# A change to a kernel

A Trainium2 kernel in raw Bass. Each change is traced through the code before it is run; then its result is given, and at the end why.

## The inputs

From the reference program:

~~~python
kernel_name = 'mk_seq_postln_d2_jaxref_r4_8a5948'
~~~

The reference program's inputs, by name, type and shape:

~~~text
L0_attn_x: float32 [4, 1024, 256]
L0_attn_Wq: float32 [256, 256]
L0_attn_Wk: float32 [256, 256]
L0_attn_Wv: float32 [256, 512]
L0_attn_Wg: float32 [256, 512]
L0_attn_Wgk1: float32 [256, 16]
L0_attn_Wgk2: float32 [16, 256]
L0_attn_bgk2: float32 [256]
L0_attn_Wo: float32 [512, 256]
L0_attn_rms_w: float32 [128]
L0_ffn_ln_gamma: float32 [256]
L0_ffn_ln_beta: float32 [256]
L0_ffn_router_w: float32 [8, 256]
L0_ffn_gate_up_w: float32 [8, 1536, 256]
L0_ffn_down_w: float32 [8, 256, 768]
L0_ffn_shared_gate_up_w: float32 [512, 256]
L0_ffn_shared_down_w: float32 [256, 256]
L1_attn_Wq: float32 [512, 256]
L1_attn_bq: float32 [512]
L1_attn_Wk: float32 [512, 256]
L1_attn_bk: float32 [512]
L1_attn_Wv: float32 [256, 256]
L1_attn_bv: float32 [256]
L1_attn_Wo: float32 [256, 256]
L1_attn_bo: float32 [256]
L1_attn_head_norm_w: float32 [16, 16]
L1_attn_lq1: float32 [16, 16]
L1_attn_lk1: float32 [16, 16]
L1_attn_lq2: float32 [16, 16]
L1_attn_lk2: float32 [16, 16]
L1_ffn_Wr: float32 [256, 8]
L1_ffn_Wi: float32 [8, 256, 256]
L1_ffn_Wo: float32 [8, 256, 256]
~~~

## The kernel

This version passes the check below. Parts that the changes do not touch are left out, as marked.

~~~python
from collections import namedtuple
from contextlib import ExitStack
import numpy as np
import concourse.bass as bass
from concourse import mybir
F32 = mybir.dt.float32
BF16 = mybir.dt.bfloat16
F32R = mybir.dt.float32r
I32 = mybir.dt.int32
U32 = mybir.dt.uint32
NT = 71
ALU = mybir.AluOpType
ACT = mybir.ActivationFunctionType
AX = mybir.AxisListType.X
HALF = (0, 1)
# ... lines 16 to 38 left out
def rows(x):
# ... lines 40 to 51 left out
    return e.activation(dst, tmp, ACT.Exp, scale=-0.5)
# ... lines 53 to 58 left out
def gla(nc, A, K, PS, D, own):
    ctx = ExitStack()
    S = GLA(K.banks[0])
    sb = lambda n, s, d=F32: ctx.enter_context(nc.sbuf_tensor(n, s, d))
# ... lines 63 to 86 left out
    ST8 = sb("S", [128, 2, 2, 4, 128])
# ... lines 88 to 98 left out
    def sp(e):
        for d, n in ((K.EPS, "c_eps"), (K.IDN, "c_idn"), (K.IREV, "c_irev"), (W1, "wgk1")):
            e.dma_start(d[:], A[n]).then_inc(S.g_ld_first, 16)
        e.dma_start(XTS[0][:].rearrange("p k b s -> p (k b) s"), A["xt"][0]).then_inc(S.g_xt0, 16)
        e.dma_start(W2[:], A["wgk2"]).then_inc(S.g_ld_first, 16)
        for n in "qkvg":
            e.dma_start(raw[n], A[f"w{n}0"]).then_inc(S.g_ld_w, 16)
        for d, n in ((TRI, "c_tri"), (MSK, "c_msk"), (RMS, "rms"), (WO, "wo0")):
            e.dma_start(d[:], A[n]).then_inc(S.g_ld_tri, 16)
        e.dma_start(XTS[1][:].rearrange("p k b s -> p (k b) s"), A["xt"][1]).then_inc(S.g_xt1, 16)
        for t in HALF:
            e.dma_start(XS[t][:], x_in[:, :, t, :]).then_inc(xs_ld[t], 16)
        for d, n in ((GAM, "gam"), (BET, "bet"), (RW, "rw")):
            e.dma_start(d[:], A[n]).then_inc(S.g_ld_out, 16)
# ... lines 113 to 116 left out
        for t in range(9):
            if t < 6:
                e.wait_ge(S.xlo, t + 1)
                e.wait_ge(S.pe_x1, t + 1)
                e.dma_start(XTS[t % 2][:].rearrange("p k b s -> p (k b) s"), A["xt"][t + 2]).then_inc(xt_ld[t % 2], 16)
# ... lines 122 to 129 left out
    def pool(e):
        for d, z in ((XG, 1.0), (QG, 0.0), (KZ, 0.0), (AT, 0.0), (ST8, 0.0), (NALL, 0.0)):
            e.memset(d[:], z).then_inc(S.g_cleared, 1)
        for t in range(9):
            u = t - 1
            if t < 8:
                for h in HALF:
# ... lines 137 to 141 left out
                    e.tensor_tensor(KG[:, h, :].rearrange("p (c s) -> p c s", s=64), KD[:, h, :].rearrange("p (c s) -> p c s", s=64),
                                    lastc, ALU.mult).then_inc(S.kg, 1)
                for b in QUAD:
# ... lines 145 to 147 left out
                    e.tensor_tensor(SG[:, b, :], SG[:, b, :], RMS[:], ALU.mult).then_inc(S.sg, 1)
            if t > 0:
# ... lines 150 to 154 left out
                e.tensor_tensor(nav[:, :, u, :], nav[:, :, u, :], BET[:].unsqueeze(1).to_broadcast([128, 4, 256]), ALU.add).then_inc(S.nr, 1)
    def act(e):
        def explog():
            e.preload_act_table_set("natural_log_exp_and_others")
        for t in range(9):
            u = t - 1
            bank = turned[t]
            if t == 0:
                e.wait_ge(S.g_xt0, 16)
                e.activation(XTH[:], XTS[0][:], ACT.Copy).then_inc(S.xhi, 1)
                e.wait_ge(S.g_ld_w, 64)
                for n in "qkvg":
                    e.activation(WH[n][0][:], raw[n], ACT.Copy).then_inc(S.whi, 1)
            if t < 8:
# ... lines 169 to 173 left out
                e.activation(XG[0:16, :], PS[0:16, bank[0], :], ACT.Copy).then_inc(S.xg, 1)
                explog()
                for p in HALF:
                    kb, c = bank[5 + p], slice(512 * p, 512 * p + 512)
# ... lines 178 to 187 left out
                for b in QUAD:
# ... lines 189 to 191 left out
                    e.activation(V[:, b, :], PS[:, bank[(7, 0, 5, 6)[b]], :], ACT.Copy).then_inc(S.vv, 1)
            if t > 0:
                for b in QUAD:
# ... lines 195 to 199 left out
                    e.activation(YT[:, 4 * b:4 * b + 4, :], PS[:, bank[(7, 0, 5, 6)[b]], :].rearrange("p (h s) -> p h s", h=4), ACT.Copy).then_inc(S.yt, 1)
            if t < 8:
                for h in HALF:
                    kb = bank[(7, 0)[h]]
# ... lines 204 to 207 left out
                    e.activation(EP[:, h, :], PS[:, kb, :], ACT.Exp).then_inc(S.ep, 1)
                    if t > 0:
                        e.wait_ge(S.kd, 2 * t)
                    e.activation(EM[:, h, :], PS[:, kb, :], ACT.Exp, scale=-1.0).then_inc(S.em, 1)
# ... lines 212 to 225 left out
            if t < 8:
# ... lines 227 to 232 left out
                if t < 7:
                    e.wait_ge(xt_ld[(t + 1) % 2], nth(t + 1))
                    e.wait_ge(S.pe_g, 4 * t + 4)
                    e.activation(XTH[:], XTS[(t + 1) % 2][:], ACT.Copy).then_inc(S.xhi, 1)
# ... lines 237 to 250 left out
    def dve(e):
        ln_free = [0]
        for t in range(9):
# ... lines 254 to 256 left out
            if t == 0:
                e.wait_ge(S.xhi, 1)
                e.tensor_tensor(XTL[:], XTS[0][:], XTH[:].bitcast(F32), ALU.subtract).then_inc(S.xlo, 1)
                for i, n in enumerate("qkvg"):
                    e.wait_ge(S.whi, i + 1)
                    e.tensor_tensor(WH[n][1][:], raw[n], WH[n][0][:].bitcast(F32), ALU.subtract).then_inc(S.wlo, 1)
            if t < 8:
                for p in HALF:
# ... lines 265 to 268 left out
                    e.scalar_tensor_tensor(out=GG[:, c], in0=PS[:, bank[5 + p], :], scalar=0.0, in1=GA[:, c],
                                           op0=ALU.min, op1=ALU.subtract).then_inc(S.gg, 1)
                for h in HALF:
# ... lines 272 to 287 left out
                    e.tensor_tensor(KD[:, h, :], PS[:, bank[3 + h], :], EM[:, h, :], ALU.mult).then_inc(S.kd, 1)
# ... lines 289 to 317 left out
            if t < 7:
                e.wait_ge(S.xhi, t + 2)
                e.tensor_tensor(XTL[:], XTS[(t + 1) % 2][:], XTH[:].bitcast(F32), ALU.subtract).then_inc(S.xlo, 1)
# ... lines 321 to 325 left out
            def turn_out():
                for k in HALF:
# ... lines 328 to 330 left out
                    e.tensor_copy(NTT[:, k], rows(PS[:, bank[1 + k], :])).then_inc(S.ntt, 1)
            if t < 8:
                for c in HALF:
                    if c == 1 and t > 0:
                        turn_out()
                    for h in HALF:
                        for b in QUAD:
# ... lines 338 to 344 left out
                            e.scalar_tensor_tensor(out=ST8[:, 1 - c, h, b, :], in0=ST8[:, c, h, b, :], scalar=ecol,
                                                   in1=PS[:, bank[5 + h], 128 * b:128 * b + 128], op0=ALU.mult, op1=ALU.add).then_inc(S.ss, 1)
# ... lines 347 to 577 left out
def moe(nc, A, K, PS, D, own, before):
    ctx = ExitStack()
    S = MOE(K.banks[1])
    sb = lambda n, s, d=F32: ctx.enter_context(nc.sbuf_tensor(n, s, d))
# ... lines 582 to 611 left out
    def sp(e):
        leave(e, K, before)
        for d, n in ((SLT, "c_slt"), (CNT, "c_cnt")):
            e.dma_start(d[:], A[n]).then_inc(S.m_ld_cnt, 16)
        for d, n in ((SGU, "sgu"), (SDN, "sdn")):
            e.dma_start(d, A[n]).then_inc(S.m_ld_shared, 16)
        def expert(x, c0=0, c1=4608):
            e.dma_start(WALL[:, 4608 * x + c0:4608 * x + c1], A["we"][x][:, c0:c1]).then_inc(S.m_ld_we, 16)
# ... lines 620 to 665 left out
    def act(e):
        leave(e, K, before)
        def turned(t):
            for k in HALF:
# ... lines 670 to 672 left out
                e.activation(SNT[:, k, :], PS[:, k, :], ACT.Copy).then_inc(S.snt, 1)
# ... lines 674 to 691 left out
        for s in range(NT + 1):
            if s > 0:
# ... lines 694 to 697 left out
                e.activation(HB[:, 768:1536], PS[:, b0:b0 + 2, :].rearrange("p k s -> p (k s)")[:, 0:768], ACT.Copy).then_inc(S.ht, 1)
# ... lines 699 to 704 left out
    def dve(e):
        leave(e, K, before)
        v = Vector(e, own.dve)
        def hidden(t):
            for f in HALF:
# ... lines 710 to 713 left out
                e.tensor_tensor(SHS[:, f, :], PS[:, 3 + 2 * f, :], SU, ALU.mult).then_inc(S.shs, 1)
        def added(t):
            for p in HALF:
                kb = (7, 0)[p] if t == 0 else 6 + p
                e.wait_ge(S.pe_sdn, 2 * t + p + 1)
                e.wait_ge(xr_ld[t % 2], nth(t))
                e.tensor_tensor(XR[t % 2][:, 2 * p:2 * p + 2, :], XR[t % 2][:, 2 * p:2 * p + 2, :],
                                PS[:, kb, :].rearrange("p (b d) -> p b d", b=2), ALU.add).then_inc(S.sxa, 1)
        v.red(C.M1[:], K.LGA[:], ALU.max)
        v.wait()
        e.tensor_tensor(C.LG[:], K.LGA[:], UP8(C.M1[:]), ALU.subtract).then_inc(S.lgs, 1)
# ... lines 725 to 727 left out
        e.tensor_tensor(C.R1[:], C.M2[:], C.M1[:], ALU.subtract).then_inc(S.gap, 1)
# ... lines 729 to 736 left out
        for x in range(8):
            n = own.dve.on(e.tensor_tensor_scan(INC[:, :, x], ONE[:, 0:32], TOT[:, :, x], 0.0, ALU.mult, ALU.add))
# ... lines 739 to 741 left out
        v.put(e.tensor_tensor(C32, INC[:, 31, :].unsqueeze(2).to_broadcast([128, 8, 32]), CNT[:, 0:32].unsqueeze(1).to_broadcast([128, 8, 32]), ALU.is_gt))
        v.red(TL[:], C32, ALU.add)
        v.wait()
        v.put(e.tensor_tensor_scan(IT[:], ONE[:, 0:8], TL[:], 0.0, ALU.mult, ALU.add))
        v.tt(BT[:], IT[:], TL[:], ALU.subtract)
        v.tt(POS, INC[:], TOT, ALU.subtract)
# ... lines 748 to 750 left out
        v.put(e.scalar_tensor_tensor(out=POS, in0=BT[:].unsqueeze(1).to_broadcast([128, 32, 8]), scalar=128.0, in1=POS, op0=ALU.mult, op1=ALU.add))
        for k, oh in enumerate((C.OH, C.LG)):
            v.tt(C.T8[:], oh[:], POS, ALU.mult)
# ... lines 754 to 757 left out
        v.tt(CT, IT[:].unsqueeze(1).to_broadcast([128, 72, 8]), CNT[:, 32:104].unsqueeze(2).to_broadcast([128, 72, 8]), ALU.is_le)
        v.red(TE[:], CT, ALU.add)
        v.wait()
        v.put(e.tensor_scalar(TE[:], TE[:], 7.0, 4608.0, ALU.min, ALU.mult))
# ... lines 762 to 767 left out
        v.tt(GT[1][:], C.R1[:], GT[0][:], ALU.mult)
# ... lines 769 to 779 left out
        for s in range(NT + 1):
            if s < NT:
# ... lines 782 to 787 left out
                e.tensor_tensor(HI, gu[:, 768:1536], SI[:], ALU.mult).then_inc(S.hh, 1)
# ... lines 789 to 795 left out
    def pe(e):
# ... lines 797 to 799 left out
        def turn(t):
            for k in HALF:
                if t > 0:
                    e.wait_ge(S.snt, 2 * t - 1 + k)
                if t == 2 and k == 0:
                    e.wait_ge(S.sxa, 2)
                for b in QUAD:
                    a = e.transpose(PS[:, k, 128 * b:128 * b + 128], nav[:, b, t, 128 * k:128 * k + 128], idn[:])
                a.then_inc(S.pe_snt, 1)
# ... lines 809 to 820 left out
        def down(t):
            e.wait_ge(S.shs, 2 * t + 2)
            for p in HALF:
                kb = (7, 0)[p] if t == 0 else 6 + p
# ... lines 825 to 833 left out
                for j in HALF:
                    b = 2 * p + j
                    for f in HALF:
                        a = e.matmul(PS[:, kb, 256 * j:256 * j + 256], SHS[:, f, 128 * b:128 * b + 128], SDN[:, f, :], start=f == 0, stop=f == 1)
                a.then_inc(S.pe_sdn, 1)
        turn(0)
        up(0)
        turn(1)
# ... lines 842 to 848 left out
        for t in range(1, 8):
            if t < 7:
                turn(t + 1)
# ... lines 852 to 908 left out
def feed(n):
    if n < 6:
        g, i = 0, n
    else:
        g, i = (n - 6) // 7 + 1, (n - 6) % 7
        if g == 8:
            return "turn", 7, 0
        if i == 2:
            return "turn", g - 1, 0
        i -= i > 2
    return ("sum", g, i) if i < 4 else (("root", "norm")[i - 4], g, 0)
def rope(nc, A, K, PS, D, own, before):
    ctx = ExitStack()
    S = ROPE(K.banks[0])
    sb = lambda n, s, d=F32: ctx.enter_context(nc.sbuf_tensor(n, s, d))
# ... lines 924 to 950 left out
    def sp(e):
# ... lines 952 to 955 left out
        for i in HALF:
            e.dma_start(WW[i], A["wqk"][i]).then_inc(S.r_ld_ww, 16)
            e.dma_start(BQK[i], A["bqk_all"][i]).then_inc(S.r_ld_ww, 16)
        for d, n in ((WV1, "wv1"), (BV, "bv"), (BB, "bqk"), (CS[0], "c_cs")):
            e.dma_start(d[:], A[n]).then_inc(S.r_ld_v, 16)
# ... lines 961 to 983 left out
    def pool(e):
# ... lines 985 to 1000 left out
        for i in range(32):
            z = TT[i % NP]
            for h, op in ((0, ALU.subtract), (1, ALU.add)):
# ... lines 1004 to 1007 left out
    def act(e):
        leave(e, K, before)
        def bring(n):
            what, g, _ = feed(n)
# ... lines 1012 to 1014 left out
            if what == "turn":
                c = slice(512 * g, 512 * g + 512)
                for k in HALF:
                    e.wait_ge(S.pe_rx, 2 * g + k + 1)
                    e.activation(XH[:, k, c], PS[:, 6 + k, :], ACT.Copy).then_inc(S.r_xhi, 1)
        def high(i):
# ... lines 1021 to 1023 left out
            e.activation(PP[i % NP][:, 0, :, :], TT[i % NP][:, 0:2, :], ACT.Copy).then_inc(S.r_hi, 1)
# ... lines 1025 to 1033 left out
        for i in HALF:
            e.activation(WWH[i][:], WW[i], ACT.Copy).then_inc(S.r_wwhi, 1)
        e.wait_ge(S.r_mxw, 4)
        n = own.act.on(e.activation(RW[:], MW[:], ACT.Ln, scale=256.0))
        e.wait_ge(own.act.sem, n)
        e.activation(RW[:], RW[:], ACT.Exp, scale=0.5).then_inc(S.r_rtw, 1)
# ... lines 1040 to 1043 left out
        e.activation(CS[1][:], CS[0][:], ACT.Copy, scale=CQ[:, 1:2]).then_inc(S.r_cs, 1)
        e.wait_ge(S.r_cs, 1)
        e.activation(CS[0][:], CS[0][:], ACT.Copy, scale=CQ[:, 0:1]).then_inc(S.r_cs, 1)
        e.activation(WVH[:], WV1[:], ACT.Copy).then_inc(S.r_vhi, 1)
# ... lines 1048 to 1053 left out
    def dve(e):
        leave(e, K, before)
        def bring(n):
            what, g, i = feed(n)
            xs = [X[:, 4 * g + j, :] for j in range(4)]
            if what == "sum":
                t = 4 * g + i
                for k in HALF:
# ... lines 1062 to 1070 left out
                    e.scalar_tensor_tensor(out=X[:, t, :], in0=YG[z][:], scalar=GT[k][:, t:t + 1],
                                           in1=(XL[g % 2][:, i, :], X[:, t, :])[k], op0=ALU.mult, op1=ALU.add).then_inc(S.r_cmb, 1)
# ... lines 1073 to 1078 left out
            if what == "turn":
                c = slice(512 * g, 512 * g + 512)
                for k in HALF:
                    e.wait_ge(S.r_xhi, 2 * g + k + 1)
                    e.tensor_tensor(XO[:, k, c], PS[:, 6 + k, :], XH[:, k, c].bitcast(F32), ALU.subtract).then_inc(S.r_xlo, 1)
        def split_weights(i):
            e.wait_ge(S.r_wwhi, i + 1)
            e.tensor_tensor(WWL[i][:], WW[i], WWH[i][:].bitcast(F32), ALU.subtract).then_inc(S.r_wwlo, 1)
        def low(i):
            e.wait_ge(S.r_hi, i + 1)
            e.tensor_tensor(PP[i % NP][:, 1, :, :], TT[i % NP][:, 0:2, :], PP[i % NP][:, 0, :, :], ALU.subtract).then_inc(S.r_lo, 1)
# ... lines 1090 to 1104 left out
        e.scalar_tensor_tensor(out=K.SCL[:], in0=BD[:, 0:1], scalar=0.25 * 2.0 / LARGEST / LARGEST, in1=BD[:, 1:2], op0=ALU.mult, op1=ALU.mult)
        e.wait_ge(own.dve.sem, n)
        e.tensor_scalar(CQ[:], CQ[:], LARGEST / 2.0 ** 0.5, None, ALU.mult).then_inc(S.r_cq, 1)
# ... lines 1108 to 1110 left out
        e.tensor_tensor(WVL[:], WV1[:], WVH[:].bitcast(F32), ALU.subtract).then_inc(S.r_vlo, 1)
# ... lines 1112 to 1115 left out
        for i in range(32):
            b, qi, c, hf = place(i)
            ka = 2 * (i % 3)
            for h in HALF:
                for o, f in ((0, h), (1, 1 - h)):
# ... lines 1121 to 1124 left out
                    a = e.scalar_tensor_tensor(out=TT[i % NP][:, 2 * o + h, :], in0=PS[:, ka + o, :], scalar=BB[:, qi, 2 * c + o:2 * c + o + 1],
                                               in1=CS[qi][:, f, 512 * hf:512 * hf + 512], op0=ALU.add, op1=ALU.mult)
# ... lines 1127 to 1131 left out
            if i % 4 == 3:
                j = i // 4
                for h in HALF:
# ... lines 1135 to 1139 left out
                    e.tensor_tensor(
                        VS[hf][:, 2 * h:2 * h + 2, 0:272].rearrange("p i (h d) -> p i h d", d=17)[:, :, :, 0:16],
                        PS[:, 6 + h, :].rearrange("p (i h d) -> p i h d", i=2, d=16),
                        BV[:].rearrange("p (h d) -> p h d", d=16).unsqueeze(1).to_broadcast([128, 2, 16, 16]), ALU.add).then_inc(S.r_val, 1)
        low(31)
    def pe(e):
        leave(e, K, before)
        idn = K.IDN
        def bring(n):
            what, g, _ = feed(n)
            if what == "turn":
# ... lines 1151 to 1209 left out
ATT = group("""a_ld_m a_ld_w a_ld_lq a_qk0 a_qk1 a_qk2 a_qk3 a_row0 a_row1 a_row2 a_row3 a_vp0 a_vp1
    pe_mx mx mxc pe_nm mhi mlow pe_sc ex sel pe_av ot0 ot1 pe_hd ohs rcp nlr hd oa sq1 sq2 ms rt osc1 osc2 pe_pj pj pe_op op mv4 rs4 xd
    ones_k lam1 lam2 lamx nlam hnw bo idb mr""")
LAG = 2
MAXUNIT = 2.0 ** 15
def attention(nc, A, K, PS, D, own, before, keep):
    ctx = ExitStack()
    S = ATT(K.banks[1])
    s4 = lambda n, s, d=F32: keep.enter_context(nc.sbuf_tensor(n, s, d))
# ... lines 1219 to 1225 stand in the diff
    NM = [s4(f"NM{i}", [128, 2, 2, 2, 8]) for i in range(2)]
    MP = [s4(f"MP{i}", [32, 2, 128], F16) for i in range(2)]
    OT = s4("OT", [128, 1024])
    OA = [s4(f"OA{i}", [128, 8, 256]) for i in range(2)]
    OB = s4("OB", [128, 8, 256])
    RC = s4("RC", [128, 8, 2, 2])
    OH = [s4(f"OH{i}", [128, 8, 2, 2, 17]) for i in range(2)]
    O1, O2 = s4("O1", [128, 8, 2, 16]), s4("O2", [128, 8, 2, 16])
    MS, ML = s4("MS", [128, 128]), s4("ML", [128, 128])
    QS = [sb(f"QS{i}", [128, 2, 1024], F16) for i in range(4)]
# ... lines 1236 to 1241 stand in the diff
    ctx.close()
    qk_ld = (S.a_qk0, S.a_qk1, S.a_qk2, S.a_qk3)
    row_ld = (S.a_row0, S.a_row1, S.a_row2, S.a_row3)
    vp_ld = (S.a_vp0, S.a_vp1)
    last = lambda i, y: (i, y, 128 * (i // 4 * 4), 128 * (i % 4 + 1))
    units = [[(i, y, 0, 512)] for i in range(4, 8) for y in HALF]
    units += [[last(i, y)] for i in (2, 3, 6, 7) for y in HALF]
    units += [[last(i, y) for y in HALF] for i in (1, 5)] + [[last(i, y) for y in HALF for i in (0, 4)]]
    slots = [2 * n + s for n in range(12) for s in HALF if 2 * n + s not in (3, 7, 11, 15, 21)]
    unit_of = dict(zip(slots, range(19)))
    NU = len(units)
# ... lines 1253 to 1255 left out
    turns = {}
    order = []
    def turn(key, sem, value):
        n = len(order)
        turns[key] = (2 * (n % 2), order[n - 2] if n > 1 else None)
        order.append((sem, value))
    for w in range(-2, 32):
# ... lines 1263 to 1279 stand in the diff
    turn(("heads", 31), S.ohs, 32)
    for k in HALF:
        turn(("join", 3, k), S.pj, 7 + k)
    for q in HALF:
        turn(("out", 3, q), S.op, 7 + q)
    pairs_free = order[-2:]
    pv = lambda k: PS[:, k:k + 2, :]
    flat2 = lambda k: pv(k).rearrange("p k s -> p (k s)")
    singles = (4, 5, 6)
    def span(m):
        p, kt = blocks[m % 12]
        q0 = max(128 * kt, 512 * p)
# ... lines 1292 to 1298 stand in the diff
        e.wait_ge(S.ones_k, 8)
        def fetch(v):
            b, g = v // 8, v % 8
            if v > 3:
                e.wait_ge(S.pe_av, 12 * (v - 3))
            for x in HALF:
                for qi, d, both, high in ((0, QS[v % 4], 0, 32), (1, KS[v % 4], 16, 0)):
# ... lines 1306 to 1309 left out
        def put_rows(v):
            e.wait_ge(S.mlow, v + 1)
            for x in HALF:
                for p in HALF:
                    r = 64 * x + 48 + p
                    e.dma_start(QS[v % 4][r:r + 1, :, :], MP[v % 2][16 * x:16 * x + 16, p, :]).then_inc(row_ld[v % 4], 16)
# ... lines 1316 to 1322 left out
        for w in range(-2, 32):
            if w >= 1 and w + 1 < 32:
                put_rows(w + 1)
            if w >= 0 and w + 3 < 32:
                fetch(w + 3)
            if w < 0:
                put_rows(w + 2)
            if w % 8 == 3 and w // 8 < 3:
                values(w // 8 + 1)
    def pool(e):
        before.done(e)
        for i in (1, 3):
            for x in HALF:
                e.memset(KS[i][64 * x + 32:64 * x + 64], MAXUNIT).then_inc(S.ones_k, 1)
        e.wait_ge(S.ones_k, 8)
        e.wait_ge(S.a_ld_w, 48)
        for b in QUAD:
            e.tensor_tensor(X[:, 8 * b:8 * b + 8, :], X[:, 8 * b:8 * b + 8, :], BO[:].unsqueeze(1).to_broadcast([128, 8, 256]), ALU.add).then_inc(S.bo, 1)
        def add_heads(v):
# ... lines 1342 to 1345 left out
            e.tensor_tensor(RC[:, :, :, 1], RC[:, :, :, 1], NL[:, 2 * g:2 * g + 2].unsqueeze(1).to_broadcast([128, 8, 2]), ALU.mult).then_inc(S.nlr, 1)
            if v > 0:
                e.wait_ge(S.oa, v)
            e.tensor_tensor(O1[:], o[:, :, :, 0, 0:16], RC[:, :, :, 0].unsqueeze(3).to_broadcast(b4), ALU.mult)
            e.wait_ge(S.nlr, v + 1)
            e.tensor_tensor(O2[:], o[:, :, :, 1, 0:16], RC[:, :, :, 1].unsqueeze(3).to_broadcast(b4), ALU.mult).then_inc(S.hd, 1)
# ... lines 1352 to 1355 left out
        def square(b, i):
            e.wait_ge(S.oa, 8 * b + 8)
            if b > 0:
                e.wait_ge(S.pe_op, 2 * b)
            else:
                e.wait_ge(S.lam2, 2)
            e.tensor_tensor(OB[:, i, :], OA[b % 2][:, i, :], OA[b % 2][:, i, :], ALU.mult).then_inc(S.sq1, 1)
        def scale(b, i):
            oh = OA[b % 2][:].rearrange("p i (h d) -> p (i h) d", d=16)
            e.wait_ge(S.rt, b + 1)
            e.tensor_tensor(oh[:, 16 * i:16 * i + 16, :], oh[:, 16 * i:16 * i + 16, :],
                            MS[:, 16 * i:16 * i + 16].unsqueeze(2).to_broadcast([128, 16, 16]), ALU.mult).then_inc(S.osc1, 1)
        for w in range(32):
            for s in range(24):
                m = 12 * w + s // 2
                p, kt, q0, n = span(m)
                if s % 2 and q0 == 128 * kt:
# ... lines 1373 to 1383 stand in the diff
        add_heads(31)
        for i in (0, 2, 4, 6):
            square(3, i)
        for i in (0, 2, 4, 6):
            scale(3, i)
    def roots(e, b):
        e.wait_ge(S.ms, b + 1)
        rsqrt(e, own.act, K, MS[:], MS[:], ML[:], 1.0 / 16, 1).then_inc(S.rt, 1)
    def join_out(e, b):
        for k in HALF:
            kb, _ = turns["join", b, k]
            e.wait_ge(S.pe_pj, 2 * b + k + 1)
            e.wait_ge(S.ms, b + 1)
            e.activation(OTT[:, k, :], flat2(kb), ACT.Copy).then_inc(S.pj, 1)
    def root4(e, b, q):
        e.wait_ge(S.mv4, 2 * b + q + 1)
        rsqrt(e, own.act, K, K.RS[:, 0:4], K.MV[:, 0:4, 1], K.LV[:, 0:4], 1.0, 0).then_inc(S.rs4, 1)
    def act(e):
        before.done(e)
# ... lines 1403 to 1409 stand in the diff
        def put_rows(v):
            kb, _ = turns["rows", v]
            e.wait_ge(S.pe_nm, v + 1)
            if v > 1:
                e.wait_ge(row_ld[v % 4 - 2], 64 * ((v - 2) // 4 + 1))
            e.activation(MP[v % 2][:, 0, :], PS[0:32, kb, 0:128], ACT.Copy, scale=-1.0 / MAXUNIT).then_inc(S.mhi, 1)
        for w in range(-2, 32):
            for s in range(24):
                if w >= 0:
                    m = 12 * w + s // 2
                    p, kt, q0, n = span(m)
                    for x in HALF:
                        i = 48 * w + 2 * s + x
                        e.wait_ge(S.pe_sc, i + 1)
                        if m >= NE:
                            e.wait_ge(S.pe_av, m - NE + 1)
                        elif i == 0:
                            e.wait_ge(S.mr, 1)
                        e.activation(E[:, m % NE, 2 * (s % 2) + x, 0:n], PS[:, singles[i % 3], 0:n], ACT.Exp, scale=K.SCL[:]).then_inc(S.ex, 1)
                    if s == 11:
                        e.wait_ge(S.pe_av, 12 * w + 4)
                        if w > 0:
                            e.wait_ge(S.pe_hd, w)
# ... lines 1433 to 1450 stand in the diff
        take_heads(e, 31)
    def second_half(e, w):
        e.wait_ge(S.pe_av, 12 * w + 12)
        if w > 0:
            e.wait_ge(S.pe_hd, w)
        e.activation(OT[:, 512:1024], PS[:, 7, :], ACT.Copy).then_inc(S.ot1, 1)
    def take_heads(e, v):
        kb, _ = turns["heads", v]
# ... lines 1459 to 1461 left out
        e.activation(OH[v % 2][:].rearrange("p i h m d -> p (i h m) d"), flat2(kb).rearrange("p (j d) -> p j d", d=32)[:, :, 0:17], ACT.Copy).then_inc(S.ohs, 1)
# ... lines 1463 to 1472 left out
    def out_add(e, b, q):
        kb, _ = turns["out", b, q]
        t0 = 8 * b + 4 * q
        e.wait_ge(S.pe_op, 2 * b + q + 1)
        e.wait_ge(S.bo, b + 1)
        e.tensor_tensor(X[:, t0:t0 + 4, :], X[:, t0:t0 + 4, :], pv(kb).rearrange("p k (i d) -> p (k i) d", i=2), ALU.add).then_inc(S.op, 1)
        e.wait_ge(S.op, 2 * b + q + 1)
        layernorm_stats(e, own.dve, K.ST, K.MV, [X[:, t0 + i, :] for i in range(4)]).then_inc(S.mv4, 1)
    def norm_x(e, b, q):
        xs = [X[:, 8 * b + 4 * q + i, :] for i in range(4)]
        e.wait_ge(S.rs4, 2 * b + q + 1)
        layernorm_apply(e, K, xs, xs)[-1].then_inc(S.xd, 1)
    def dve(e):
        before.done(e)
        for i in (0, 2):
            for x in HALF:
                e.memset(KS[i][64 * x + 32:64 * x + 64], MAXUNIT).then_inc(S.ones_k, 1)
        e.wait_ge(S.a_ld_lq, 16)
        n = own.dve.on(e.tensor_tensor(LQ[:, 0, :], LQ[:, 0, :], LQ[:, 1, :], ALU.mult))
        e.tensor_tensor(LQ[:, 2, :], LQ[:, 2, :], LQ[:, 3, :], ALU.mult).then_inc(S.lam2, 1)
# ... lines 1493 to 1497 left out
        n = own.dve.on(e.scalar_tensor_tensor(out=NL[:], in0=L2[:], scalar=-li, in1=L1[:], op0=ALU.add, op1=ALU.subtract))
        e.wait_ge(own.dve.sem, n)
        e.wait_ge(S.a_ld_w, 48)
        for k in HALF:
            e.tensor_scalar(WO1[:, k, :], WO1[:, k, :], HN[:, k:k + 1], 1.0 - li, ALU.mult, ALU.mult).then_inc(S.hnw, 1)
        def maximum(v, s):
            u = unit_of[s]
            parts = units[u]
            i, y, c0, n = parts[0]
            kb, _ = turns["max", v, s]
            nm = NM[v % 2][:, int(i > 3 and c0 == 0)]
            e.wait_ge(S.pe_mx, NU * v + u + 1)
            if v > 1 and u == 0:
                e.wait_ge(S.pe_nm, v - 1)
            both = nm.rearrange("p x y i -> p (x y) i")
            if len(parts) == 1:
                src, dst = pv(kb)[:, :, 0:n], nm[:, :, y, i]
            elif len(parts) == 2:
                src, dst = flat2(kb).rearrange("p (j s) -> p j s", j=4), both[:, :, i]
            else:
                src, dst = flat2(kb).rearrange("p (j t s) -> p j t s", j=4, t=2), both[:, :, 0:8:4]
            e.tensor_reduce(dst, src, AX, ALU.max).then_inc(S.mx, 1)
        def put_rows(v):
            kb, _ = turns["rows", v]
            e.wait_ge(S.mhi, v + 1)
            e.scalar_tensor_tensor(out=MP[v % 2][:, 1, :], in0=PS[0:32, kb, 0:128], scalar=-1.0 / MAXUNIT, in1=MP[v % 2][:, 0, :],
                                   op0=ALU.mult, op1=ALU.subtract).then_inc(S.mlow, 1)
        def combine(v):
            nm = NM[v % 2][:].rearrange("p c x y i -> p c (x y) i")
            e.wait_ge(S.mx, NU * v + NU)
            e.tensor_tensor(nm[:, 0, :, 4:8], nm[:, 0, :, 4:8], nm[:, 1, :, 4:8], ALU.max).then_inc(S.mxc, 1)
        for w in range(-2, 32):
            for s in range(24):
                if w + 2 < 32 and s in unit_of:
# ... lines 1532 to 1549 stand in the diff
    def pe_heads(e, v):
        kb, free = turns["heads", v]
        e.wait_ge(*free)
        e.wait_ge(S.ot0, v + 1)
        e.wait_ge(S.ot1, v + 1)
        for i in range(8):
            a = e.transpose(PS[:, kb + i // 4, 128 * (i % 4):128 * (i % 4) + 128], OT[:, 128 * i:128 * i + 128], K.IDN[:])
        a.then_inc(S.pe_hd, 1)
    def pe_join(e, b):
        for k in HALF:
            kb, free = turns["join", b, k]
# ... lines 1561 to 1564 left out
            for i in range(8):
                a = e.transpose(PS[:, kb + i // 4, 128 * (i % 4):128 * (i % 4) + 128], OA[b % 2][:, i, 128 * k:128 * k + 128], K.IDN[:])
            a.then_inc(S.pe_pj, 1)
    def pe_out(e, b, q):
        kb, free = turns["out", b, q]
        e.wait_ge(*free)
        e.wait_ge(S.pj, 2 * b + 2)
        e.wait_ge(S.hnw, 2)
        for i in QUAD:
            t = 4 * q + i
            o = PS[:, kb + i // 2, 256 * (i % 2):256 * (i % 2) + 256]
            for k in HALF:
                a = e.matmul(o, OTT[:, k, 128 * t:128 * t + 128], WO1[:, k, :], start=k == 0, stop=k == 1)
        a.then_inc(S.pe_op, 1)
    def pe(e):
        before.done(e)
        def products(m, half):
# ... lines 1582 to 1597 left out
            c0, c1 = (256 * half, min(n, 256 * half + 256))
            for jj in QUAD:
                hd = 2 * g + jj // 2
                a = e.matmul(PS[32 * jj:32 * jj + 32, 7, 512 - n + c0:512 - n + c1], VP[b % 2][:, kt, 17 * hd:17 * hd + 32],
                             E[:, m % NE, jj, c0:c1], start=kt == 0 and half == 0, stop=True, skip_group_check=True)
            if c1 == n:
                a.then_inc(S.pe_av, 1)
        def maximum(v, s):
            parts = units[unit_of[s]]
            kb, free = turns["max", v, s]
            q, k = QS[v % 4], KS[v % 4]
# ... lines 1609 to 1632 stand in the diff
            e.wait_ge(*free)
            e.wait_ge(S.mxc, v + 1)
# ... lines 1635 to 1640 stand in the diff
                    y = s % 2
                    for x in HALF:
                        i = 48 * w + 2 * s + x
                        r = slice(64 * x, 64 * x + 50)
                        if i > 2:
                            e.wait_ge(S.ex, i - 2)
                        e.wait_ge(row_ld[w % 4], 64 * (w // 4 + 1))
                        if i == 0:
# ... lines 1649 to 1669 stand in the diff
            products(m, 0)
            products(m, 1)
        pe_heads(e, 31)
    stage = namedtuple("Stage", "pe dve act pool sp")(pe, dve, act, pool, sp)
    parts = dict(S=S, OA=OA, OB=OB, MS=MS, turns=turns, pairs_free=pairs_free, roots=roots, join_out=join_out, root4=root4, means=means, out_add=out_add,
                 norm_x=norm_x, pe_heads=pe_heads, pe_join=pe_join, pe_out=pe_out)
    return stage, namedtuple("Parts", parts)(**parts)
MIX = group("""x_ld_w x_ld_r x_st0 x_st1 pe_tx tx zhi zlo pe_jn chi clo pe_lg2 lgs2 probs2 wts1 wts2 comb pe_y yadd mv5 rs5 yn""")
def mix(nc, A, K, PS, D, own, out, at, keep):
    S = MIX(K.banks[2])
    T = at.S
    X, OA, OB = K.X, at.OA, at.OB
    sb = lambda n, s, d=F32: keep.enter_context(nc.sbuf_tensor(n, s, d))
# ... lines 1683 to 1707 left out
    def sp(e):
        e.wait_ge(T.pe_av, 384)
        e.dma_start(RW2[:], A["wr2"]).then_inc(S.x_ld_r, 16)
        for x in range(8):
            e.dma_start(WI[:, x], A["wi"][x]).then_inc(S.x_ld_w, 16)
            e.dma_start(WO2[:, x], A["wo2"][x]).then_inc(S.x_ld_w, 16)
# ... lines 1714 to 1718 left out
    def act(e):
        def turned(n, k):
            bank, _ = uses["x", n, k]
# ... lines 1722 to 1730 left out
            e.activation(xf[:, k, :], PS[:, bank, :], ACT.Copy).then_inc(S.tx, 1)
            if k == 1:
                e.wait_ge(S.tx, 2 * n + 2)
                e.activation(ZH[:, :, c], xf, ACT.Copy).then_inc(S.zhi, 1)
        def join(x):
            bank, _ = uses["join", x, 0]
            e.wait_ge(S.pe_jn, x + 1)
            e.activation(CH[:, :, x, :], PS[:, bank, :].rearrange("p (m o) -> p m o", m=2), ACT.Copy).then_inc(S.chi, 1)
# ... lines 1739 to 1747 left out
        at.root4(e, 3, 0)
        at.root4(e, 3, 1)
# ... lines 1750 to 1757 left out
    def dve(e):
        v = Vector(e, own.dve)
        def turned(n):
            c = slice(512 * n, 512 * n + 512)
            e.wait_ge(S.zhi, n + 1)
            e.tensor_tensor(ZL[:, :, c], XF[n % 2], ZH[:, :, c].bitcast(F32), ALU.subtract).then_inc(S.zlo, 1)
        def join(x):
            bank, _ = uses["join", x, 0]
            e.wait_ge(S.chi, x + 1)
            e.tensor_tensor(CL[:, :, x, :], PS[:, bank, :].rearrange("p (m o) -> p m o", m=2), CH[:, :, x, :].bitcast(F32), ALU.subtract).then_inc(S.clo, 1)
        def square(i):
            e.wait_ge(T.oa, 32)
            e.wait_ge(T.pe_op, 6)
            e.tensor_tensor(OB[:, i, :], OA[1][:, i, :], OA[1][:, i, :], ALU.mult).then_inc(T.sq2, 1)
        def scale(i):
            oh = OA[1][:].rearrange("p i (h d) -> p (i h) d", d=16)
            e.wait_ge(T.rt, 4)
            e.tensor_tensor(oh[:, 16 * i:16 * i + 16, :], oh[:, 16 * i:16 * i + 16, :],
                            at.MS[:, 16 * i:16 * i + 16].unsqueeze(2).to_broadcast([128, 16, 16]), ALU.mult).then_inc(T.osc2, 1)
        for n in range(6):
            turned(n)
            join(n)
            if n in (1, 2):
                square(4 * n - 3)
                square(4 * n - 1)
                if n == 2:
                    at.means(e, 3)
            if n in (4, 5):
                scale(4 * n - 15)
                scale(4 * n - 13)
        join(6)
        join(7)
        at.out_add(e, 3, 0)
        at.norm_x(e, 3, 0)
        at.out_add(e, 3, 1)
        at.norm_x(e, 3, 1)
# ... lines 1794 to 1798 left out
        e.tensor_tensor(C.LG[:], pl, UP8(C.M1[:]), ALU.subtract).then_inc(S.lgs2, 1)
        e.wait_ge(S.probs2, 1)
        choose_after(v, K, C)
        v.tt(C.OH[:], C.OH[:], UP8(C.M1[:]), ALU.mult)
        v.tt(C.LG[:], C.LG[:], UP8(C.M2[:]), ALU.mult)
        v.tt(COMB[:], C.OH[:], C.LG[:], ALU.add)
        v.wait()
        for n in range(8):
            for i in QUAD:
                t = 4 * n + i
                for ep in QUAD:
                    g = 16 * n + 4 * i + ep
                    e.wait_ge(S.pe_y, g + 1)
                    for j in HALF:
                        if 2 * ep + j:
                            v.wait()
                        a = e.scalar_tensor_tensor(out=X[:, t, :], in0=PS[:, g % 7, 256 * j:256 * j + 256], scalar=COMB[:, t, 2 * ep + j:2 * ep + j + 1],
                                                   in1=X[:, t, :], op0=ALU.mult, op1=ALU.add)
# ... lines 1817 to 1828 left out
    def pe(e):
        idn = K.IDN
        def turned(n, k):
            bank, _ = uses["x", n, k]
# ... lines 1833 to 1837 left out
        def join(x):
            bank, _ = uses["join", x, 0]
# ... lines 1840 to 1862 left out
        at.pe_out(e, 3, 0)
        at.pe_out(e, 3, 1)
# ... lines 1865 to 1886 left out
def program(nc, A, out):
    with ExitStack() as ctx:
        PS = ctx.enter_context(nc.psum_tensor("PS", [128, 8, 512], F32))
        sb = lambda n, s, d=F32, c=ctx: c.enter_context(nc.sbuf_tensor(n, s, d))
# ... lines 1891 to 1894 left out
        small.update(NALL=sb("NALL", [128, 32, 256], F32, first), LGA=sb("LGA", [128, 32, 8], F32, first), X=None,
                     banks=[[ctx.enter_context(nc.semaphore(f"s{i}_{j}")) for j in range(n)] for i, n in enumerate((57, 53, 22))],
# ... lines 1897 to 1900 left out
        D = dict(XS=dram("xs_sorted", (128 * NT, 256)), YS=dram("ys_sorted", (128 * NT, 256)), XR=dram("x_resid", (128, 32, 256)),
                 PARTS=dram("parts", (2, 4, 2, 4, 128, 1024), F16), VP=dram("values", (4, 128, 8, 288)))
        D = namedtuple("Dram", D)(**D)
        own = {n: Step(ctx.enter_context(nc.semaphore(f"own_{n}"))) for n in ("dve", "act", "pool")}
        own = namedtuple("Own", own)(**own)
        st_gla = gla(nc, A, K, PS, D, own)
        st_moe = moe(nc, A, K, PS, D, own, st_gla)
        first.close()
        K = K._replace(X=sb("X", [128, 32, 256]))
        st_rope = rope(nc, A, K, PS, D, own, st_moe)
        late = ExitStack()
        st_att, parts = attention(nc, A, K, PS, D, own, st_rope, late)
        st_mix = mix(nc, A, K, PS, D, own, out, parts, late)
        stages = (st_gla, st_moe, st_rope, st_att, st_mix)
        with nc.Block() as block:
            @block.sync
            def _(e):
# ... lines 1918 to 1920 left out
            def _(e):
# ... lines 1922 to 1924 left out
            def _(e):
# ... lines 1926 to 1928 left out
            def _(e):
# ... lines 1930 to 1932 left out
            def _(e):
# ... lines 1934 to 1936 left out
def layout(inputs):
    f = lambda n: np.ascontiguousarray(np.asarray(inputs[n]))
    kc = lambda w: np.ascontiguousarray(w.reshape(-1, 128, w.shape[-1]).transpose(1, 0, 2))
    bc = lambda v, n=128: np.ascontiguousarray(np.broadcast_to(v.reshape(1, -1), (n, v.size)))
    a = {}
    x = f("L0_attn_x")
    a["x"] = np.ascontiguousarray(x.reshape(32, 128, 256).transpose(1, 0, 2))
    a["xt"] = np.ascontiguousarray(x.reshape(4, 8, 128, 2, 128).transpose(1, 4, 3, 0, 2).reshape(8, 128, 8, 128))
    a["wq0"], a["wk0"], a["wv0"], a["wg0"] = (kc(f("L0_attn_W" + n)) for n in "qkvg")
    a["wgk1"] = kc(f("L0_attn_Wgk1"))
    a["wgk2"] = np.concatenate([f("L0_attn_Wgk2"), f("L0_attn_bgk2").reshape(1, 256), np.zeros((111, 256), np.float32)])
    a["wo0"] = kc(f("L0_attn_Wo"))
    a["rms"] = bc(np.tile(f("L0_attn_rms_w"), 4))
    a["gam"], a["bet"] = bc(f("L0_ffn_ln_gamma")), bc(f("L0_ffn_ln_beta"))
    i = np.arange(128)
    same = (i[:, None] // 64) == (i[None, :] // 64)
    up = same & (i[:, None] <= i[None, :])
    a["c_tri"] = up.astype(np.float32) / 16
    a["c_msk"] = up.astype(np.int32)
    a["c_idn"] = np.eye(128, dtype=np.float32)
    a["c_eps"] = np.tile(np.array([1e-5, 1e-6, 1.0, 0.0], np.float32), (128, 1))
    a["c_irev"] = np.tile(np.arange(8, 0, -1).astype(np.float32), (128, 1))
    tk = lambda w: kc(np.ascontiguousarray(w.T))
    a["rw"] = tk(f("L0_ffn_router_w"))
    a["we"] = np.stack([np.concatenate([tk(g).reshape(128, -1), tk(d).reshape(128, -1)], 1)
                        for g, d in zip(f("L0_ffn_gate_up_w"), f("L0_ffn_down_w"))])
    a["c_slt"] = (i[:, None] < i[None, :]).astype(np.float32)
    a["c_cnt"] = np.tile(np.concatenate([128.0 * np.arange(32), np.arange(72)]).astype(np.float32), (128, 1))
    a["sgu"], a["sdn"] = tk(f("L0_ffn_shared_gate_up_w")), tk(f("L0_ffn_shared_down_w"))
    order = np.array([32 * (2 * g + y) + 16 * c + 8 * h + d
# ... lines 1967 to 1970 left out
        w.append(tk(W[order]))
        bb.append(v[order].reshape(4, 128).T)
        ball.append(bc(v))
    a["wqk"], a["bqk_all"] = np.stack(w), np.stack(ball)
    a["bqk"] = np.ascontiguousarray(np.stack(bb, 1))
    inv = (1.0 / np.float32(10000.0) ** (np.arange(8, dtype=np.float32) / np.float32(8))).astype(np.float32)
    ang = (np.arange(1024, dtype=np.float32)[None, :] * inv[:, None]).astype(np.float32)
# ... lines 1978 to 1984 stand in the diff
    a["lam"] = np.ascontiguousarray(np.stack([bc(f("L1_attn_" + n)) for n in ("lq1", "lk1", "lq2", "lk2")], 1))
    a["wr2"] = kc(f("L1_ffn_Wr"))
    a["wi"] = np.stack([tk(w) for w in f("L1_ffn_Wi")])
    a["wo2"] = np.stack([kc(w) for w in f("L1_ffn_Wo")])
    return a
def kernel(**inputs):
    import concourse.bacc as bacc
# ... lines 1992 to 1999 left out
    return np.ascontiguousarray(got.transpose(1, 0, 2).reshape(4, 1024, 256))
~~~

## The check

Each version is built for the chip and then run in the instruction-level simulator with its race detector on. The run must end, and the outputs must be finite and agree with the reference within bounds. A version can fail by a data race, a semaphore race, a deadlock, NaN or inf, wrong values, a read of memory that it has not written, or a refusal by the build. The simulator fills memory that was never written with NaN and refuses most reads of bytes that still belong to an earlier tile.

## Change 1, to the kernel above

~~~diff
--- before.py
+++ after.py
@@ -1219,7 +1219,6 @@
     sb = lambda n, s, d=F32: ctx.enter_context(nc.sbuf_tensor(n, s, d))
     X = K.X
     NE = 4
-    IDB, MR = s4("IDB", [128, 128], BF16), s4("MR", [128, 128], BF16)
     WO1 = s4("WO1", [128, 2, 256])
     BO, HN = s4("BO", [128, 256]), s4("HN", [128, 2])
     L1, L2, NL = s4("L1", [128, 16]), s4("L2", [128, 16]), s4("NL", [128, 16])
@@ -1236,6 +1235,7 @@
     KS = [sb(f"KS{i}", [128, 2, 1024], F16) for i in range(4)]
     VP = [sb(f"VP{i}", [128, 8, 288]) for i in range(2)]
     E = sb("E", [128, NE, 4, 512])
+    IDB, MR = sb("IDB", [128, 128], BF16), sb("MR", [128, 512], BF16)
     LQ = OB[:].rearrange("p i d -> p (i d)").rearrange("p (a d) -> p a d", d=256)
     OTT = OB[:].rearrange("p i d -> p (i d)").rearrange("p (k s) -> p k s", k=2)
     li = 0.8 - 0.6 * 1.0
@@ -1263,17 +1263,17 @@
         for s in range(24):
             if w + 2 < 32 and s in unit_of:
                 turn(("max", w + 2, s), S.mx, NU * (w + 2) + unit_of[s] + 1)
-            if w >= 1 and s == 2 and w + 1 < 32:
+            if w >= 1 and s == 4 and w + 1 < 32:
                 turn(("rows", w + 1), S.mlow, w + 2)
             if w >= 1 and s == 6:
                 turn(("heads", w - 1), S.ohs, w)
             if tail(w) is not None:
                 b = tail(w)
-                if s == 5:
+                if s == 9:
                     for k in HALF:
                         turn(("join", b, k), S.pj, 2 * b + k + 1)
-                if s in (8, 13):
-                    q = s // 13
+                if s in (12, 17):
+                    q = s // 17
                     turn(("out", b, q), S.op, 2 * b + q + 1)
         if w < 0:
             turn(("rows", w + 2), S.mlow, w + 3)
@@ -1292,7 +1292,7 @@
         return p, kt, q0, 512 * p + 512 - q0
     def sp(e):
         before.done(e)
-        e.dma_start(E[:, 0, 0, 0:128], A["c_mrc"]).then_inc(S.a_ld_m, 16)
+        e.dma_start(E[:, 0, 0, :], A["c_mrc"]).then_inc(S.a_ld_m, 16)
         for d, n in ((WO1, "wo1"), (BO, "bo"), (HN, "hn")):
             e.dma_start(d[:], A[n]).then_inc(S.a_ld_w, 16)
         e.dma_start(LQ[:, 0:4, :], A["lam"]).then_inc(S.a_ld_lq, 16)
@@ -1373,11 +1373,11 @@
                     e.wait_ge(S.ex, 4 * m + 4)
                     e.affine_select(out=E[:, m % NE, :, 0:128], in_=E[:, m % NE, :, 0:128], pattern=[[0, 4], [1, 128]],
                                     compare_op=ALU.is_ge, fill=0.0, base=0, channel_multiplier=-1).then_inc(S.sel, 1)
-                if w >= 1 and s == 10:
+                if w >= 1 and s == 12:
                     add_heads(w - 1)
                 if w >= 8 and w % 8 == 0:
-                    if 11 <= s < 19:
-                        square(w // 8 - 1, s - 11)
+                    if 13 <= s < 21:
+                        square(w // 8 - 1, s - 13)
                 if tail(w) is not None and s < 4:
                     scale(tail(w), 2 * s)
                     scale(tail(w), 2 * s + 1)
@@ -1403,7 +1403,7 @@
         e.preload_act_table_set("natural_log_exp_and_others")
         e.activation(IDB[:], K.IDN[:], ACT.Copy).then_inc(S.idb, 1)
         e.wait_ge(S.a_ld_m, 16)
-        e.activation(MR[:], E[:, 0, 0, 0:128], ACT.Copy).then_inc(S.mr, 1)
+        e.activation(MR[:], E[:, 0, 0, :], ACT.Copy).then_inc(S.mr, 1)
         for i, (d, s) in enumerate(((L1, S.lam1), (L2, S.lam2))):
             e.wait_ge(s, (1, 2)[i])
             e.activation(d[:], d[:], ACT.Exp).then_inc(S.lamx, 1)
@@ -1433,18 +1433,18 @@
                         e.activation(OT[:, 0:512], PS[:, 7, :], ACT.Copy).then_inc(S.ot0, 1)
                 if w >= 1 and s == 3:
                     second_half(e, w - 1)
-                if w >= 1 and s == 8:
+                if w >= 1 and s == 9:
                     take_heads(e, w - 1)
-                if w >= 1 and s == 4 and w + 1 < 32:
+                if w >= 1 and s == 6 and w + 1 < 32:
                     put_rows(w + 1)
-                if w >= 8 and w % 8 == 0 and s == 22:
+                if w >= 8 and w % 8 == 0 and s == 23:
                     roots(e, w // 8 - 1)
                 if tail(w) is not None:
                     b = tail(w)
-                    if s == 5:
+                    if s == 10:
                         join_out(e, b)
-                    if s in (10, 15):
-                        root4(e, b, s // 15)
+                    if s in (14, 19):
+                        root4(e, b, s // 19)
             if w < 0:
                 put_rows(w + 2)
         second_half(e, 31)
@@ -1532,18 +1532,18 @@
                     maximum(w + 2, s)
                     if unit_of[s] == NU - 1:
                         combine(w + 2)
-                if w >= 1 and s == 2 and w + 1 < 32:
+                if w >= 1 and s == 8 and w + 1 < 32:
                     put_rows(w + 1)
-                if w >= 1 and s == 9:
+                if w >= 1 and s == 11:
                     denominators(e, w - 1)
-                if w >= 8 and w % 8 == 0 and s == 20:
+                if w >= 8 and w % 8 == 0 and s == 21:
                     means(e, w // 8 - 1)
                 if tail(w) is not None:
                     b = tail(w)
-                    if s in (8, 13):
-                        out_add(e, b, s // 13)
                     if s in (12, 17):
-                        norm_x(e, b, s // 17)
+                        out_add(e, b, s // 17)
+                    if s in (16, 21):
+                        norm_x(e, b, s // 21)
             if w < 0:
                 put_rows(w + 2)
         denominators(e, 31)
@@ -1609,24 +1609,20 @@
             if free:
                 e.wait_ge(*free)
             e.wait_ge(qk_ld[v % 4], 128 * (v // 4 + 1))
+            i, y, c0, n = parts[0]
+            masked = c0 + n == 128 * (i + 1)
+            if masked:
+                if v == 0 and unit_of[s] < 9:
+                    e.wait_ge(S.idb, 1)
+                    e.wait_ge(S.mr, 1)
+                for x in HALF:
+                    e.matmul(PS[:, kb + x, 0:n * len(parts)].rearrange("p (z s) -> p z s", s=n), IDB[:],
+                             MR[:, 512 - n:512].unsqueeze(1).to_broadcast([128, len(parts), n]), start=True, stop=False, skip_group_check=True)
             for z, (i, y, c0, n) in enumerate(parts):
                 for x in HALF:
                     r = slice(64 * x, 64 * x + 48)
-                    a = e.matmul(PS[:, kb + x, n * z:n * z + n], q[r, y, 128 * i:128 * i + 128], k[r, y, c0:c0 + n], start=True, stop=True, skip_group_check=True)
-            if c0 + n < 128 * (i + 1):
-                a.then_inc(S.pe_mx, 1)
-        def masks(v, s):
-            parts = units[unit_of[s]]
-            kb, _ = turns["max", v, s]
-            i, y, c0, n = parts[0]
-            if c0 + n < 128 * (i + 1):
-                return
-            if v == 0 and unit_of[s] < 9:
-                e.wait_ge(S.idb, 1)
-                e.wait_ge(S.mr, 1)
-            for x in HALF:
-                o = PS[:, kb + x, 0:n * len(parts)].rearrange("p (z s) -> p z s", s=n)[:, :, n - 128:n]
-                a = e.matmul(o, IDB[:], MR[:].unsqueeze(1).to_broadcast([128, len(parts), 128]), start=False, stop=True, skip_group_check=True)
+                    a = e.matmul(PS[:, kb + x, n * z:n * z + n], q[r, y, 128 * i:128 * i + 128], k[r, y, c0:c0 + n],
+                                 start=not masked, stop=True, skip_group_check=True)
             a.then_inc(S.pe_mx, 1)
         def put_rows(v):
             kb, free = turns["rows", v]
@@ -1635,6 +1631,8 @@
             e.transpose(PS[0:32, kb, 0:128], NM[v % 2][:, 0].rearrange("p x y i -> p (x y i)"), K.IDN[:]).then_inc(S.pe_nm, 1)
         for w in range(-2, 32):
             for s in range(24):
+                if w + 2 < 32 and s in unit_of:
+                    maximum(w + 2, s)
                 if w >= 0:
                     m = 12 * w + s // 2
                     p, kt, q0, n = span(m)
@@ -1649,21 +1647,18 @@
                             e.wait_ge(S.ones_k, 8)
                         e.matmul(PS[:, singles[i % 3], 0:n], KS[w % 4][r, y, 128 * kt:128 * kt + 128], QS[w % 4][r, y, q0:q0 + n],
                                  start=True, stop=True).then_inc(S.pe_sc, 1)
-                if w + 2 < 32 and s in unit_of:
-                    maximum(w + 2, s)
-                    masks(w + 2, s)
                 if w >= 0 and m >= LAG:
                     products(m - LAG, s % 2)
-                if w >= 1 and s == 2 and w + 1 < 32:
+                if w >= 1 and s == 4 and w + 1 < 32:
                     put_rows(w + 1)
                 if w >= 1 and s == 6:
                     pe_heads(e, w - 1)
                 if tail(w) is not None:
                     b = tail(w)
-                    if s == 5:
+                    if s == 9:
                         pe_join(e, b)
-                    if s in (8, 13):
-                        pe_out(e, b, s // 13)
+                    if s in (12, 17):
+                        pe_out(e, b, s // 17)
             if w < 0:
                 put_rows(w + 2)
         for m in range(384 - LAG, 384):
@@ -1978,7 +1973,7 @@
     row = np.arange(128) // 2 % 8
     a["c_cs"] = np.ascontiguousarray(np.stack([np.cos(ang)[row], np.sin(ang)[row]], 1).astype(np.float32))
     later = np.where(i[None, :] > i[:, None], -1e30, 0.0).astype(np.float32)
-    a["c_mrc"] = later
+    a["c_mrc"] = np.concatenate([np.zeros((128, 384), np.float32), later], 1)
     a["wv1"], a["wo1"] = tk(f("L1_attn_Wv")), tk(f("L1_attn_Wo"))
     a["bv"], a["bo"] = bc(f("L1_attn_bv")), bc(f("L1_attn_bo"))
     a["hn"] = np.ascontiguousarray(f("L1_attn_head_norm_w").reshape(2, 128).T)
~~~

### Trace

1. The hunks in diff order.
 - `IDB` and `MR` move from the `keep` stack (`s4`) to `sb`, placed after `E`. `MR` grows from 128 to 512 bf16 columns.
 - Turn list: "rows" moves from s=2 to s=4, "join" from 5 to 9, "out" from 8/13 to 12/17. "heads" stays at 6.
 - SP: the `c_mrc` load now covers `E[:, 0, 0, :]`, 512 columns.
 - Pool: `add_heads` moves 10→12, and `square` moves from 11..18 to 13..20.
 - ACT: the `MR` copy is 512 wide. `take_heads` moves 8→9, `put_rows` 4→6, `roots` 22→23, `join_out` 5→10, `root4` 10/15→14/19.
 - DVE: `put_rows` moves 2→8, `denominators` 9→11, `means` 20→21, `out_add` 8/13→12/17, `norm_x` 12/17→16/21.
 - PE `maximum`: a mask matmul now opens the bank and the q·k matmuls follow. `masks` is removed.
 - PE loop: `maximum` goes ahead of the score matmuls. `put_rows` moves 2→4, join 5→9, out 8/13→12/17.
 - Host: `c_mrc` becomes 384 zero columns followed by the 128-column triangle.

2. Storage of `IDB` and `MR`. The new sizes are 256 B and 1024 B per partition, so total growth is 768 B. Could later tensors of `mix` overlay them, since `ctx.close()` frees the region? The printed loads of `mix` begin after `e.wait_ge(T.pe_av, 384)`. The last mask matmul belongs to v=31, issued at w=29, and PE matmuls complete in program order, so that use is long over. The addresses are not printed, but on the visible lines this closes.

3. Who writes `MR` before its first read? SP loads 512 fp32 columns into `E[:, 0, 0, :]`, and `c_mrc` is 128 by 384+128=512, so the shapes agree. ACT waits `a_ld_m` 16, copies all 512 columns and increments `mr`. The first masked unit waits `idb` 1 and `mr` 1 when v is 0. The first exp into `E` (i==0) waits `mr` 1 as well. Closed.

4. Mask values and accumulation. For i in 4..7 with (c0,n)=(0,512), c0+n=512 is below 128*(i+1)≥640, so these units are unmasked and use `start=True`. For `last(7, y)`: c0=512, n=512, sum 1024=128*8, masked, and `MR[:, 0:512]` gives zeros then the triangle. For `last(2, y)`: c0=0, n=384, slice `MR[:, 128:512]`, triangle in columns 256..383. For the four-part unit n=128, i=4 or 0: the four blocks fill 512 columns with the triangle.
 The mask matmul starts each bank once over n*len(parts) columns, at most 512. The Trainium skill's PSUM page says a start clears the bank's bits, sets those of the columns written, and later matmuls without it add where the bit is set. The q·k matmuls cover exactly those columns with `start=False`. Each bank `kb + x` has its own start. Values close.

5. Are the turn order and the PE issue order still the same? Turn list at w: max at s=4, rows, max at s=5, max at s=6, heads, and so on. PE at each s calls `maximum`, then the score, `products`, `put_rows` at 4, `pe_heads` at 6, join at 9, out at 12/17. The sequences match, so bank pairs alternate consistently.

6. `turn` gives each entry `order[n - 2]` as its free condition. The slots are 2n+s without 3, 7, 11, 15, 21: 0,1,2,4,5,6,8,9,10,12,13,14,16,17,18,19,20,22,23, which is 19 units. Slot 4 is unit 3, slot 5 is unit 4 and slot 6 is unit 5. Take w=1, the first trip with rows inside the loop. Let max(3,4) be turn n. Then rows(2) is n+1, max(3,5) is n+2 and max(3,6) is n+3.
 - max(3,5) frees on turn n: `mx` for slot 4.
 - max(3,6) frees on turn n+1, rows(2): `S.mlow` at value w+2 = 3.

7. Who brings `mlow` to 3? Only DVE's `put_rows` increments it on the printed lines. `put_rows(0)` and `put_rows(1)` at w=-2 and -1 give 2, and `put_rows(2)` gives 3. In the new DVE loop that call stands under `if w >= 1 and s == 8 and w + 1 < 32`, after the `maximum` calls of slots 4, 5, 6 and 8.

8. Does DVE reach s=8 at w=1? At s=6 it calls `maximum(3, 6)`, which executes `e.wait_ge(S.pe_mx, NU * v + u + 1)` = 19*3+5+1 = 63. The increment to 63 is the last q·k matmul of PE's `maximum(3, 6)`. PE's queue arrives at that call at the head of s=6 and first runs `if free: e.wait_ge(*free)`, that is `mlow >= 3`. So PE waits for DVE's `put_rows(2)`, which sits behind DVE's `maximum(3, 6)`, which waits for PE's matmul.

9. Could another engine break the ring? ACT's `put_rows(2)` at s=6 raises only `mhi`, and `mlow` still needs DVE. ACT itself waits at s=6 for `pe_sc`, whose matmul now stands after PE's `maximum` in that slot, so even `mhi` is not reached. That makes a second ring member, not an exit. Each instruction stream runs its waits in program order.

10. Was the ring absent earlier? With rows at s=2 the turns were max(3,2), rows(2), max(3,4), max(3,5), the last freeing on rows. DVE's `put_rows` stood at s=2, ahead of its `maximum` at 4 and 5. ACT's at s=4 needed only scores through s=4, which PE issued before reaching slot 5. So the earlier layout had an exit. The new DVE position is past the slot that depends on it.

11. Remaining places, briefly. Join turns sit at s=9 with ACT at 10; out turns at 12/17 have DVE at the same s. These come only at `tail(w)`, whose definition is left out, and the ring at w=1 precedes any batch tail. Pool's `square` and `scale` moves use waits that travel inside the helpers.

12. Weighing. Storage, mask content and accumulation close. The PE/DVE ring on `mlow` 3 and `pe_mx` 63 is independent of timing and is met in the attention stage at w=1, s=6. No unordered access is found ahead of it. The forecast is that the run stops with PE, DVE and ACT waiting on each other.

Verdict before the run: it deadlocks (chance of passing: 3 in 100).

### Result

The version deadlocked.

~~~text
DeadlockException: Deadlock detected!
simulate(): machine quiescent with 29 timeline(s) still parked — deadlock:
  core 0 I-13584: parked on SemWait { wait: SyncWait { sync_type: semaphore, id: 170, ant_name: Some("s1_13"), wait_mode: sem_ge_imm, wait_value: Some(63), wait_reg: None }, receive_overhead_ns: 7 }
  core 0 I-1869: parked on SemWait { wait: SyncWait { sync_type: semaphore, id: 177, ant_name: Some("s1_20"), wait_mode: sem_ge_imm, wait_value: Some(64), wait_reg: None }, receive_overhead_ns: 35 }
[cut]
~~~

## Trying a fix

Steps 6 to 9 found it: `s1_13` at 63 is `pe_mx` in DVE's `maximum(3, 6)`; `s1_20` at 64 is `ex`, Pool at m=15. Rows must finish by slot 5. Likewise `take_heads` must precede slot 9's exp wait, and `join_out` slot 10's.

~~~diff
--- before.py
+++ after.py
@@ -1434,7 +1434,7 @@
                 if w >= 1 and s == 3:
                     second_half(e, w - 1)
-                if w >= 1 and s == 9:
+                if w >= 1 and s == 8:
                     take_heads(e, w - 1)
-                if w >= 1 and s == 6 and w + 1 < 32:
+                if w >= 1 and s == 5 and w + 1 < 32:
                     put_rows(w + 1)
                 if w >= 8 and w % 8 == 0 and s == 23:
@@ -1442,5 +1442,5 @@
                 if tail(w) is not None:
                     b = tail(w)
-                    if s == 10:
+                    if s == 9:
                         join_out(e, b)
                     if s in (14, 19):
@@ -1533,5 +1533,5 @@
                     if unit_of[s] == NU - 1:
                         combine(w + 2)
-                if w >= 1 and s == 8 and w + 1 < 32:
+                if w >= 1 and s == 5 and w + 1 < 32:
                     put_rows(w + 1)
                 if w >= 1 and s == 11:
~~~

ACT and DVE now finish rows after slot 5, before PE's slot 6 waits on `mlow`. Heads are copied at slot 8, before PE's slot 9 waits on `ohs`; joins at slot 9, before slot 10 waits on `pj`. Out turns are freed at slots 12 and 17, ahead of maxima 14 and 19. No storage or count changes. The left-out helper waits and `tail` are the remaining risk, along with a value or race fault hidden by the deadlock. Chance of passing: 88 in 100.

The patched version passed the check.

The run confirms that the patched version ends in the simulator with correct values; it was not run on a chip. It cures the rings without adding a wait. The rows copies stand at slot 5 instead of 6 and 8, and `join_out` at 9 instead of 10; `take_heads` at 8 takes back that line of the change. No run tested the hunks singly. Reading `ex` at 64 as "Pool at m=15" rests on the left-out `blocks`, so it is likely. The printed places show no further one to mend.

## Why change 1 failed

The deciding rule comes from the code: each engine meets its waits in program order, so a bank's release must stand, on its own engine, before any wait that needs the turn two places later. PE now waits for a bank at the head of a slot, ahead of that slot's scores, so ACT's part in its release must stand before that slot's exps; for rows that part is `mhi`, on which DVE's release `mlow` waits.

Before the change, the scores came first in each slot, and rows, heads and join were released by slots 4, 8 and 5. The Trainium skill's page on debugging hangs lists unsatisfiable semaphore waits as a cause of hangs, so a chip would hang too (not run).

The trace in hindsight. The forecast was right. Steps 6 to 8 decided it. Step 9 calls ACT "a second ring member"; its placement at s=6 closes a ring by itself, so moving only DVE's call would not have been enough.

Step 11 left two later rings unexamined (not run). Max(9) is freed by heads, but `take_heads` at s=9 follows exps whose scores come after PE's `maximum` of slot 9. On a trip with a tail, max(10) is freed by join 0, while `join_out` at s=10 stands likewise. The patched version has them at s=8 and s=9. Step 11 also speaks of a move of Pool's `scale`, which is false: the diff leaves `scale` at s < 4 and moves only `square` and `add_heads` on Pool. Step 11's ordering before any tail rests on the left-out `tail`; step 2's on unprinted addresses. The deadlock left the mask values of step 4 unsettled; the patched version keeps those lines and its outputs agree with the reference.

To carry over. When a change shifts slots of a schedule that hands PSUM banks round by turns, list the turns for one trip and check that each release stands, on its own engine, before any wait that needs the turn two places later. Recheck this when PE's bank waits move ahead of the matmuls that feed the releasing engine.
